# A change to a kernel

A Trainium2 kernel in Tile for eight cores. Each change is traced through the code before it is run; then its result is given, and at the end why.

## The inputs

From the reference program:

~~~python
kernel_name = 'mk_seq_postln_d1_jaxref_r4_360aa1'
_drawn_inputs = setup_float32
def setup_float32(seed: int=0):
    np.random.seed(seed)
    _w = jnp.asarray
    def _L0_attn_setup():
        import math
        import jax, jax.numpy as jnp
        import numpy as np
        EPS_SUM = 1e-07
        EPS_NORM = 1e-12
        def _l2norm(x, axis):
            n = jnp.sqrt(jnp.sum(x * x, axis=axis, keepdims=True))
            return x / jnp.maximum(n, EPS_NORM)
        key = jax.random.key(0)
        ks = jax.random.split(key, 5)
        b, N, C = (4, 1024, 256)
        x = jax.random.normal(ks[0], (b, N, C), dtype=jnp.float32)
        Wqkv = jax.random.normal(ks[1], (C, 3 * C), dtype=jnp.float32) / math.sqrt(C)
        bqkv = jax.random.normal(ks[2], (3 * C,), dtype=jnp.float32) * 0.01
        Wln = jax.random.normal(ks[3], (C, C), dtype=jnp.float32) / math.sqrt(C)
        bln = jax.random.normal(ks[4], (C,), dtype=jnp.float32) * 0.01
        return {'x': x, 'Wqkv': Wqkv, 'bqkv': bqkv, 'Wln': Wln, 'bln': bln}
    _L0_attn_in = _L0_attn_setup()
    def _L0_ffn_setup():
        import jax, jax.numpy as jnp
        import numpy as np
        B, S, D = (4, 1024, 256)
        E, H = (16, 128)
        key = jax.random.key(0)
        k0, k1, k2, k3 = jax.random.split(key, 4)
        std = 1.0 / np.sqrt(D)
        input_tensor = jax.random.normal(k0, (B, S, D), dtype=jnp.float32)
        expert_sel = jax.random.normal(k1, (E, D), dtype=jnp.float32) * std
        keys = jax.random.normal(k2, (E, D, H), dtype=jnp.float32) * std
        values = jax.random.normal(k3, (E, H, D), dtype=jnp.float32) * (1.0 / np.sqrt(E * H))
        return {'input_tensor': input_tensor, 'expert_sel': expert_sel, 'keys': keys, 'values': values}
    _L0_ffn_in = _L0_ffn_setup()
    _d = {'L0_attn_x': _L0_attn_in['x'], 'L0_attn_Wqkv': _L0_attn_in['Wqkv'], 'L0_attn_bqkv': _L0_attn_in['bqkv'], 'L0_attn_Wln': _L0_attn_in['Wln'], 'L0_attn_bln': _L0_attn_in['bln'], 'L0_ffn_expert_sel': _L0_ffn_in['expert_sel'], 'L0_ffn_keys': _L0_ffn_in['keys'], 'L0_ffn_values': _L0_ffn_in['values']}
    _x0 = _d['L0_attn_x']
    _d['L0_attn_x'] = jax.random.normal(jax.random.fold_in(jax.random.key(0), 1), (8, 1024, 256), dtype=_x0.dtype)
    del _x0
    return _d
def setup_float32(seed=0):
    import zlib
    import numpy as np
    out = dict(_drawn_inputs(seed))
    spreads = {}
    factors = {'L0_attn_bln': 8.0}
    for name, (base, spread) in spreads.items():
        noise = np.random.default_rng([zlib.crc32(name.encode()), seed]).standard_normal(out[name].shape)
        drawn = base * np.exp(spread * noise) if base else spread * noise
        out[name] = jnp.asarray(drawn.astype(out[name].dtype))
    for name, factor in factors.items():
        out[name] = (out[name] * factor).astype(out[name].dtype)
    return out
def setup_inputs():
    return {k: jnp.asarray(v).astype(jnp.bfloat16) for k, v in setup_float32(0).items()}
~~~

## The kernel

This version passes the check below. Lines that stand in the diff are not repeated here, as marked.

~~~python
import concourse.bass as bass
import concourse.tile as tile
from concourse import mybir
from concourse.libnrt import PhysicalAddress, logical_to_physical_core_id
from concourse.replica_groups import get_dma_mask_from_physical
P = 128
N = 1024
# ... lines 8 to 14 stand in the diff
ALU = mybir.AluOpType
def input_shard_spec():
    return {"L0_attn_x": (("core_a", "core_b", "hbm"), None, None)}
def _phys(arm, rank):
    base = arm.logical - arm.logical % 8
    return logical_to_physical_core_id(base + rank, arm.node_id_4, trn_type="TRN2")
def kernel(tc, ins, outs):
    nc = tc.nc
    x = ins["L0_attn_x"]
    wqkv = ins["L0_attn_Wqkv"]
    bqkv = ins["L0_attn_bqkv"]
    wln = ins["L0_attn_Wln"]
    bln = ins["L0_attn_bln"]
    esel = ins["L0_ffn_expert_sel"]
    keys = ins["L0_ffn_keys"]
    values = ins["L0_ffn_values"]
# ... lines 31 to 142 stand in the diff
            nc.scalar.activation(out=k2[:], in_=ps[:], func=ACT.Square, accum_out=s[:])
            b = wk.tile([P, 1], FP, name="kb")
            nc.vector.tensor_scalar(out=b[:], in0=s[:], scalar1=1e-7, scalar2=None, op0=ALU.add)
# ... lines 146 to 310 stand in the diff
~~~

## The check

Each version is built for the chip and then run in the instruction-level simulator with its race detector on. The run must end, and the outputs must be finite and agree with the reference within bounds. A version can fail by a data race, a semaphore race, a deadlock, NaN or inf, wrong values, a read of memory that it has not written, or a refusal by the build. The simulator fills memory that was never written with NaN and refuses most reads of bytes that still belong to an earlier tile. Tile gives a tile its slot at its first write; tiles of one tag take their slots in the order in which the code first writes them, while other ready work may be reordered; a deadlock over slots is found when the kernel is built. The race detector takes semaphore waits and drains, with what follows from them, as order. Queue order serves between TensorE's matmuls and transposes, except in the row-tile case below; on another engine it does not order a compute instruction's write after an earlier compute instruction's read, whatever the distance. It also counts as data races, when nothing orders them, two engines on one PSUM bank and 32-partition quadrant, reads included; two matmuls from different row tiles of one tiling mode into one bank and quadrant; and two Pool instructions in which different Q7 cores both read or both write the same 16 partitions, the cores being counted from each operand's start partition. A wait on an engine's compute instruction covers its earlier compute instructions. Most reads of SBUF or PSUM bytes last written under another tensor's name are refused, padding included.

## Change 1, to the kernel above

~~~diff
--- before.py
+++ after.py
@@ -8,7 +8,8 @@
 C = 256
 T = N // P
 E = 16
-NPIECE = 4
+G = 4
+PIECES = ((0, 2), (2, 2), (4, 2), (6, 1), (7, 1))
 BF = mybir.dt.bfloat16
 FP = mybir.dt.float32
 ACT = mybir.ActivationFunctionType
@@ -31,112 +32,103 @@
     out = outs[0]
     with (
         tc.sbuf_pool(name="cst", bufs=1) as cst,
-        tc.sbuf_pool(name="wk", bufs=3) as wk,
+        tc.sbuf_pool(name="wk", bufs=8) as wk,
         tc.psum_pool(name="pb", bufs=4) as pb,
         tc.tile_pool(name="dr", bufs=1, space=bass.MemoryType.DRAM) as dr,
     ):
-        x_sb = cst.tile([P, T, C], BF, name="x_sb")
-        w_sb = cst.tile([P, 2, 768], BF, name="w_sb")
+        x_sb = [cst.tile([P, 2, C], BF, name=f"x_sb{g}") for g in range(G)]
+        wq_sb = cst.tile([P, 2, C], BF, name="wq_sb")
+        wk_sb = cst.tile([P, 2, C], BF, name="wk_sb")
+        wv_sb = cst.tile([P, 2, C], BF, name="wv_sb")
         wln_sb = cst.tile([P, 2, C], BF, name="wln_sb")
-        brow = cst.tile([P, 768], BF, name="brow")
+        brow = cst.tile([P, 512], BF, name="brow")
         browc = cst.tile([P, 512], BF, name="browc")
         bvcol = cst.tile([P, 2], BF, name="bvcol")
         blnb = cst.tile([P, C], BF, name="blnb")
         es_sb = cst.tile([P, C], BF, name="es_sb")
-        keys_sb = cst.tile([P, E, 2, P], BF, name="keys_sb")
-        val_sb = cst.tile([P, E, C], BF, name="val_sb")
-        nc.vector.memset(browc[:], 0.0)
-        nc.vector.memset(es_sb[:], 0.0)
-        xv_ = x[0].rearrange("(p t) c -> p t c", t=T)
-        for j in range(2):
-            nc.sync.dma_start(out=x_sb[:, 4 * j:4 * j + 4, :], in_=xv_[:, 4 * j:4 * j + 4, :])
-        nc.scalar.dma_start(out=w_sb[:], in_=wqkv[:, :].rearrange("(p k) n -> p k n", k=2))
-        nc.scalar.dma_start(out=wln_sb[:], in_=wln[:, :].rearrange("(p k) n -> p k n", k=2))
-        nc.sync.dma_start(out=brow[0:1, :], in_=bqkv[:].rearrange("(o n) -> o n", o=1))
-        nc.sync.dma_start(out=bvcol[:], in_=bqkv[512:768].rearrange("(p k) -> p k", k=2))
-        nc.sync.dma_start(out=blnb[:], in_=bln[:].rearrange("(o n) -> o n", o=1).to_broadcast([P, C]))
+        keys_sb = [cst.tile([P, 4, 2, P], BF, name=f"keys_sb{j}") for j in range(4)]
+        val_sb = [cst.tile([P, 4, C], BF, name=f"val_sb{j}") for j in range(4)]
+        xd = x[0].rearrange("(p t) c -> p t c", t=T)
+        wd = wqkv[:, :].rearrange("(p k) n -> p k n", k=2)
+        kd = keys[:, :, :].rearrange("e (p k) h -> p e k h", k=2)
+        vd = values[:, :, :].rearrange("e h d -> h e d")
+        nc.scalar.dma_start(out=wk_sb[:], in_=wd[:, :, C:2 * C])
+        nc.sync.dma_start(out=x_sb[0][:], in_=xd[:, 0:2, :])
+        nc.sync.dma_start(out=x_sb[1][:], in_=xd[:, 2:4, :])
+        nc.scalar.dma_start(out=brow[0:1, :], in_=bqkv[0:512].rearrange("(o n) -> o n", o=1))
+        nc.gpsimd.dma_start(out=bvcol[:], in_=bqkv[512:768].rearrange("(p k) -> p k", k=2))
+        nc.gpsimd.dma_start(out=blnb[:], in_=bln[:].rearrange("(o n) -> o n", o=1).to_broadcast([P, C]))
+        nc.sync.dma_start(out=wv_sb[:], in_=wd[:, :, 2 * C:3 * C])
+        nc.sync.dma_start(out=wln_sb[:], in_=wln[:, :].rearrange("(p k) n -> p k n", k=2))
+        nc.sync.dma_start(out=x_sb[2][:], in_=xd[:, 4:6, :])
+        nc.sync.dma_start(out=x_sb[3][:], in_=xd[:, 6:8, :])
+        nc.sync.dma_start(out=wq_sb[:], in_=wd[:, :, 0:C])
         nc.sync.dma_start(out=es_sb[0:E, :], in_=esel[:, :])
-        kv_ = keys[:, :, :].rearrange("e (p k) h -> p e k h", k=2)
-        vv_ = values[:, :, :].rearrange("e h d -> h e d")
         for j in range(4):
-            nc.sync.dma_start(out=keys_sb[:, 4 * j:4 * j + 4], in_=kv_[:, 4 * j:4 * j + 4])
+            nc.sync.dma_start(out=keys_sb[j][:], in_=kd[:, 4 * j:4 * j + 4])
         for j in range(4):
-            nc.sync.dma_start(out=val_sb[:, 4 * j:4 * j + 4], in_=vv_[:, 4 * j:4 * j + 4])
+            nc.sync.dma_start(out=val_sb[j][:], in_=vd[:, 4 * j:4 * j + 4])
         ident = cst.tile([P, P], BF, name="ident")
         nc.gpsimd.memset(ident[:], 0.0)
         nc.gpsimd.affine_select(out=ident[:], in_=ident[:], compare_op=ALU.not_equal, fill=1.0,
                                 base=0, pattern=[[-1, P]], channel_multiplier=1)
+        row0 = cst.tile([P, P], BF, name="row0")
+        nc.vector.memset(browc[:], 0.0)
+        nc.vector.memset(row0[:], 0.0)
+        nc.vector.memset(row0[0:1, :], 1.0)
         ones = cst.tile([P, 1], BF, name="ones")
-        nc.gpsimd.memset(ones[:], 1.0)
-        row0 = cst.tile([P, P], BF, name="row0")
-        nc.gpsimd.memset(row0[:], 0.0)
-        nc.gpsimd.memset(row0[0:1, :], 1.0)
+        nc.vector.memset(ones[:], 1.0)
+        nc.vector.memset(es_sb[:], 0.0)
         eps5 = cst.tile([P, 1], FP, name="eps5")
-        nc.gpsimd.memset(eps5[:], 1e-5)
-        mhalf = cst.tile([P, 1], FP, name="mhalf")
-        nc.gpsimd.memset(mhalf[:], -0.5)
-        wsum = cst.tile([P, 2, 2], FP, name="wsum")
-        wqk = cst.tile([P, 2, 512], BF, name="wqk")
-        nc.vector.reduce_sum(out=wsum[:], in_=w_sb[:, :, 0:512].rearrange("p k (g c) -> p k g c", g=2),
-                             axis=mybir.AxisListType.X)
-        nc.vector.tensor_scalar(out=wsum[:], in0=wsum[:], scalar1=1.0 / C, scalar2=None, op0=ALU.mult)
-        for k in range(2):
-            for g in range(2):
-                nc.vector.tensor_scalar(out=wqk[:, k, g * C:(g + 1) * C], in0=w_sb[:, k, g * C:(g + 1) * C],
-                                        scalar1=wsum[:, k, g:g + 1], scalar2=None, op0=ALU.subtract)
-        bsum = cst.tile([1, 2], FP, name="bsum")
-        nc.vector.reduce_sum(out=bsum[:], in_=brow[0:1, 0:512].rearrange("p (g c) -> p g c", g=2),
-                             axis=mybir.AxisListType.X)
-        nc.vector.tensor_scalar(out=bsum[:], in0=bsum[:], scalar1=1.0 / C, scalar2=None, op0=ALU.mult)
-        for g in range(2):
-            nc.vector.tensor_scalar(out=browc[0:1, g * C:(g + 1) * C], in0=brow[0:1, g * C:(g + 1) * C],
-                                    scalar1=bsum[:, g:g + 1], scalar2=None, op0=ALU.subtract)
-        bvrep = cst.tile([P, 2, P], BF, name="bvrep")
-        nc.vector.tensor_copy(out=bvrep[:], in_=bvcol[:].unsqueeze(2).to_broadcast([P, 2, P]))
-        xb = cst.tile([P, T, C], FP, name="xb")
-        for t in range(T):
-            nc.gpsimd.tensor_tensor(out=xb[:, t, :], in0=x_sb[:, t, :], in1=blnb[:], op=ALU.add)
-        xT = cst.tile([P, 2, N], BF, name="xT")
-        for g in range(2):
+        nc.vector.memset(eps5[:], 1e-5)
+        mhalf = cst.tile([P, 2], FP, name="mhalf")
+        nc.vector.memset(mhalf[:], -0.5)
+        selp = [cst.tile([P, P], BF, name=f"selp{g}") for g in range(G)]
+        for g in range(G):
+            nc.gpsimd.memset(selp[g][:], 0.0)
+        dum = cst.tile([P, 2], FP, name="dum")
+        nc.scalar.activation(out=dum[:, 0:1], in_=eps5[:], func=ACT.Sqrt)
+        junk = cst.tile([P, C], BF, name="junk")
+        def center(dst, src, name, on_act):
+            sm = cst.tile([P, 2], FP, name=f"{name}_sum")
+            if on_act:
+                for k in range(2):
+                    nc.scalar.activation(out=junk[:], in_=src[:, k, :], func=ACT.Identity, accum_out=sm[:, k:k + 1])
+            else:
+                nc.vector.reduce_sum(out=sm[:], in_=src[:], axis=mybir.AxisListType.X)
+            nc.vector.tensor_scalar(out=sm[:], in0=sm[:], scalar1=1.0 / C, scalar2=None, op0=ALU.mult)
+            for k in range(2):
+                nc.vector.tensor_scalar(out=dst[:, k, :], in0=src[:, k, :], scalar1=sm[:, k:k + 1], scalar2=None,
+                                        op0=ALU.subtract)
+        def center_row(g):
+            sl = slice(g * C, (g + 1) * C)
+            sm = cst.tile([1, 1], FP, name=f"brow_sum{g}")
+            nc.vector.reduce_sum(out=sm[:], in_=brow[0:1, sl], axis=mybir.AxisListType.X)
+            nc.vector.tensor_scalar(out=sm[:], in0=sm[:], scalar1=1.0 / C, scalar2=None, op0=ALU.mult)
+            nc.vector.tensor_scalar(out=browc[0:1, sl], in0=brow[0:1, sl], scalar1=sm[:], scalar2=None,
+                                    op0=ALU.subtract)
+        wkc = cst.tile([P, 2, C], BF, name="wkc")
+        wqc = cst.tile([P, 2, C], BF, name="wqc")
+        xT = [cst.tile([P, 2, 512], BF, name=f"xT{h}") for h in range(2)]
+        def xtrans(h):
             ps = pb.tile([P, 2, 512], BF, name="psT", tag="tr", bufs=2)
             for tt in range(4):
                 for k in range(2):
-                    nc.tensor.transpose(ps[:, k, tt * P:(tt + 1) * P], x_sb[:, 4 * g + tt, k::2], ident[:])
-            nc.vector.tensor_copy(out=xT[:, :, g * 512:(g + 1) * 512], in_=ps[:])
-        psb = pb.tile([P, 2], FP, name="psb", tag="big", bufs=4)
-        for cb in range(2):
-            nc.tensor.matmul(psb[:, cb:cb + 1], browc[:, cb * P:(cb + 1) * P], row0[:, 0:1],
-                             start=True, stop=True)
-        bq = cst.tile([P, 2], FP, name="bq")
-        nc.vector.tensor_copy(out=bq[:], in_=psb[:])
-        pst = pb.tile([P, 2, C], BF, name="pst", tag="tr", bufs=2)
-        for kj in range(2):
-            for ki in range(2):
-                nc.tensor.transpose(pst[:, kj, ki * P:(ki + 1) * P], w_sb[:, ki, 512 + kj:768:2], ident[:])
-        wvT = cst.tile([P, 2, C], BF, name="wvT")
-        nc.vector.tensor_copy(out=wvT[:], in_=pst[:])
-        wvp = cst.tile([P, 2, C], BF, name="wvp")
-        for ki in range(2):
-            psw = pb.tile([P, C], FP, name="psw", tag="big", bufs=4)
-            for kj in range(2):
-                nc.tensor.matmul(psw[:], wvT[:, kj, ki * P:(ki + 1) * P], wln_sb[:, kj, :],
-                                 start=kj == 0, stop=kj == 1)
-            nc.vector.tensor_copy(out=wvp[:, ki, :], in_=psw[:])
-        bvb = cst.tile([P, C], FP, name="bvb")
-        psv = pb.tile([P, C], FP, name="psv", tag="big", bufs=4)
-        for kj in range(2):
-            nc.tensor.matmul(psv[:], bvrep[:, kj, :], wln_sb[:, kj, :], start=kj == 0, stop=kj == 1)
-        nc.vector.tensor_copy(out=bvb[:], in_=psv[:])
+                    nc.tensor.transpose(ps[:, k, tt * P:(tt + 1) * P], x_sb[2 * h + tt // 2][:, tt % 2, k::2],
+                                        ident[:])
+            nc.vector.tensor_copy(out=xT[h][:, 0, :], in_=ps[:, 0, :])
+            nc.scalar.copy(out=xT[h][:, 1, :], in_=ps[:, 1, :])
         k2n = cst.tile([P, T, C], BF, name="k2n")
         k4n = cst.tile([P, T, C], BF, name="k4n")
         vb = cst.tile([P, T, C], BF, name="vb")
+        xb = cst.tile([P, T, C], FP, name="xb")
         xv = cst.tile([P, T, C], FP, name="xv")
-        pskv = [pb.tile([P, C], FP, name=f"pskv{i}", tag=f"acc{i}", bufs=1) for i in range(2)]
-        psks = pb.tile([P, 2], FP, name="psks", tag="tr", bufs=2)
+        def xt(t, k):
+            return xT[t // 4][:, k, (t % 4) * P:(t % 4 + 1) * P]
         def kstage(t):
             ps = pb.tile([P, C], FP, name="psk", tag="big", bufs=4)
             for k in range(2):
-                nc.tensor.matmul(ps[:], xT[:, k, t * P:(t + 1) * P], wqk[:, k, C:2 * C], start=k == 0, stop=False)
+                nc.tensor.matmul(ps[:], xt(t, k), wkc[:, k, :], start=k == 0, stop=False)
             nc.tensor.matmul(ps[:], row0[:], browc[:, C:2 * C], start=False, stop=True)
             k2 = wk.tile([P, C], BF, name="k2")
             s = wk.tile([P, 1], FP, name="ks")
@@ -146,165 +138,285 @@
             nc.vector.reciprocal(out=b[:], in_=b[:])
             nc.vector.tensor_scalar(out=k2n[:, t, :], in0=k2[:], scalar1=b[:], scalar2=None, op0=ALU.mult)
             nc.scalar.activation(out=k4n[:, t, :], in_=k2n[:, t, :], func=ACT.Square)
+        bvb = cst.tile([P, C], FP, name="bvb")
+        wvp = cst.tile([P, 2, C], BF, name="wvp")
         def vstage(t):
             ps = pb.tile([P, C], FP, name="psvv", tag="big", bufs=4)
             for k in range(2):
-                nc.tensor.matmul(ps[:], xT[:, k, t * P:(t + 1) * P], wvp[:, k, :], start=k == 0, stop=k == 1)
+                nc.tensor.matmul(ps[:], xt(t, k), wvp[:, k, :], start=k == 0, stop=k == 1)
             nc.vector.tensor_tensor(out=vb[:, t, :], in0=ps[:], in1=bvb[:], op=ALU.add)
             nc.gpsimd.tensor_tensor(out=xv[:, t, :], in0=vb[:, t, :], in1=xb[:, t, :], op=ALU.add)
+        def xbstage(t):
+            nc.gpsimd.tensor_tensor(out=xb[:, t, :], in0=x_sb[t // 2][:, t % 2, :], in1=blnb[:], op=ALU.add)
+        center(wkc, wk_sb, "wk", True)
+        xtrans(0)
+        center_row(1)
+        kstage(0)
+        kstage(1)
+        pst = pb.tile([P, 2, C], BF, name="pst", tag="tr", bufs=2)
+        for kj in range(2):
+            for ki in range(2):
+                nc.tensor.transpose(pst[:, kj, ki * P:(ki + 1) * P], wv_sb[:, ki, kj::2], ident[:])
+        wvT = cst.tile([P, 2, C], BF, name="wvT")
+        nc.vector.tensor_copy(out=wvT[:], in_=pst[:])
+        kstage(2)
+        kstage(3)
+        for ki in range(2):
+            psw = pb.tile([P, C], FP, name="psw", tag="big", bufs=4)
+            for kj in range(2):
+                nc.tensor.matmul(psw[:], wvT[:, kj, ki * P:(ki + 1) * P], wln_sb[:, kj, :],
+                                 start=kj == 0, stop=kj == 1)
+            nc.vector.tensor_copy(out=wvp[:, ki, :], in_=psw[:])
+        bvrep = cst.tile([P, 2, P], BF, name="bvrep")
+        nc.gpsimd.tensor_copy(out=bvrep[:], in_=bvcol[:].unsqueeze(2).to_broadcast([P, 2, P]))
+        psv = pb.tile([P, C], FP, name="psv", tag="big", bufs=4)
+        for kj in range(2):
+            nc.tensor.matmul(psv[:], bvrep[:, kj, :], wln_sb[:, kj, :], start=kj == 0, stop=kj == 1)
+        nc.vector.tensor_copy(out=bvb[:], in_=psv[:])
+        for t in range(T):
+            xbstage(t)
+        xtrans(1)
+        center(wqc, wq_sb, "wq", False)
+        center_row(0)
+        psb = pb.tile([P, 2], FP, name="psb", tag="big", bufs=4)
+        for cb in range(2):
+            nc.tensor.matmul(psb[:, cb:cb + 1], browc[:, cb * P:(cb + 1) * P], row0[:, 0:1],
+                             start=True, stop=True)
+        bq = cst.tile([P, 2], FP, name="bq")
+        nc.vector.tensor_copy(out=bq[:], in_=psb[:])
+        pskv = [pb.tile([P, C], FP, name=f"pskv{i}", tag=f"acc{i}", bufs=1) for i in range(2)]
+        psks = pb.tile([P, 2], FP, name="psks", tag="tr", bufs=2)
         def kvstage(t):
             for cb in range(2):
                 nc.tensor.matmul(pskv[cb][:], k2n[:, t, cb * P:(cb + 1) * P], vb[:, t, :],
                                  start=t == 0, stop=t == T - 1)
+        def ksstage(t):
             for cb in range(2):
                 nc.tensor.matmul(psks[:, cb:cb + 1], k4n[:, t, cb * P:(cb + 1) * P], ones[:],
                                  start=t == 0 and cb == 0, stop=t == T - 1 and cb == 1, skip_group_check=True)
-        for t in range(T):
-            kstage(t)
-            vstage(t)
-            if t >= 2:
-                kvstage(t - 2)
-        q2T = cst.tile([P, 2, N], BF, name="q2T")
-        q4T = cst.tile([P, 2, N], BF, name="q4T")
-        def qstage(h):
-            for cb in range(2):
-                ps = pb.tile([P, 512], FP, name="psq", tag="big", bufs=4)
-                for k in range(2):
-                    nc.tensor.matmul(ps[:], wqk[:, k, cb * P:(cb + 1) * P], xT[:, k, h * 512:(h + 1) * 512],
-                                     start=k == 0, stop=k == 1)
-                nc.scalar.activation(out=q2T[:, cb, h * 512:(h + 1) * 512], in_=ps[:], func=ACT.Square,
-                                     bias=bq[:, cb:cb + 1])
-            sl = slice(h * 512, (h + 1) * 512)
-            nc.vector.tensor_tensor(out=q4T[:, :, sl], in0=q2T[:, :, sl], in1=q2T[:, :, sl], op=ALU.mult)
+        q2T = [cst.tile([P, 2, 512], BF, name=f"q2T{h}") for h in range(2)]
+        q4T = [cst.tile([P, 2, 512], BF, name=f"q4T{h}") for h in range(2)]
+        def qstage(h, cb):
+            ps = pb.tile([P, 512], FP, name="psq", tag="big", bufs=4)
+            for k in range(2):
+                nc.tensor.matmul(ps[:], wqc[:, k, cb * P:(cb + 1) * P], xT[h][:, k, :], start=k == 0, stop=k == 1)
+            nc.scalar.activation(out=q2T[h][:, cb, :], in_=ps[:], func=ACT.Square, bias=bq[:, cb:cb + 1])
+            nc.vector.tensor_tensor(out=q4T[h][:, cb, :], in0=q2T[h][:, cb, :], in1=q2T[h][:, cb, :], op=ALU.mult)
         alpha = cst.tile([P, T], FP, name="alpha")
         def astage(h):
             ps = pb.tile([P, 4], FP, name="ps4", tag="tr", bufs=2)
             for tt in range(4):
-                t = 4 * h + tt
                 for cb in range(2):
-                    nc.tensor.matmul(ps[:, tt:tt + 1], q4T[:, cb, t * P:(t + 1) * P], ones[:],
+                    nc.tensor.matmul(ps[:, tt:tt + 1], q4T[h][:, cb, tt * P:(tt + 1) * P], ones[:],
                                      start=cb == 0, stop=cb == 1)
             a = alpha[:, 4 * h:4 * h + 4]
             nc.scalar.activation(out=a, in_=ps[:], func=ACT.Sqrt)
             nc.vector.tensor_scalar(out=a, in0=a, scalar1=1e-19, scalar2=None, op0=ALU.max)
             nc.vector.reciprocal(out=a, in_=a)
-        qstage(0)
-        kvstage(T - 2)
-        kvstage(T - 1)
+        vstage(0)
+        kstage(4)
+        kvstage(0)
+        ksstage(0)
+        vstage(1)
+        kstage(5)
+        kvstage(1)
+        ksstage(1)
+        vstage(2)
+        kstage(6)
+        kvstage(2)
+        ksstage(2)
+        vstage(3)
+        kstage(7)
+        kvstage(3)
+        ksstage(3)
+        qstage(0, 0)
+        vstage(4)
+        ksstage(4)
+        ksstage(5)
+        kvstage(4)
+        qstage(0, 1)
+        vstage(5)
+        ksstage(6)
+        ksstage(7)
         gam = cst.tile([P, 2], FP, name="gam")
         nc.scalar.activation(out=gam[:], in_=psks[:], func=ACT.Sqrt)
         nc.vector.tensor_scalar(out=gam[:], in0=gam[:], scalar1=1e-12, scalar2=32.0, op0=ALU.max, op1=ALU.mult)
         nc.vector.reciprocal(out=gam[:], in_=gam[:])
+        kvstage(5)
+        vstage(6)
+        kvstage(6)
+        vstage(7)
+        qstage(1, 0)
+        kvstage(7)
+        astage(0)
         kvs = cst.tile([P, 2, C], BF, name="kvs")
-        for cb in range(2):
-            nc.scalar.activation(out=kvs[:, cb, :], in_=pskv[cb][:], func=ACT.Identity, scale=gam[:, cb:cb + 1])
-        astage(0)
-        qstage(1)
-        x1 = cst.tile([P, T, C], BF, name="x1")
-        x1T = cst.tile([P, 2, N], BF, name="x1T")
-        def ln1(t):
-            ps = pb.tile([P, C], FP, name="pst2", tag="big", bufs=4)
-            for cb in range(2):
-                nc.tensor.matmul(ps[:], q2T[:, cb, t * P:(t + 1) * P], kvs[:, cb, :], start=cb == 0, stop=cb == 1)
-            r = wk.tile([P, C], FP, name="r")
-            nc.vector.scalar_tensor_tensor(out=r[:], in0=ps[:], scalar=alpha[:, t:t + 1], in1=xv[:, t, :],
+        nc.scalar.activation(out=kvs[:, 0, :], in_=pskv[0][:], func=ACT.Identity, scale=gam[:, 0:1])
+        nc.vector.tensor_scalar(out=kvs[:, 1, :], in0=pskv[1][:], scalar1=gam[:, 1:2], scalar2=None, op0=ALU.mult)
+        qstage(1, 1)
+        r16 = cst.tile([P, T, C], BF, name="r16")
+        rs = cst.tile([P, T], FP, name="rs")
+        rT = [cst.tile([P, 2, 2 * P], BF, name=f"rT{g}") for g in range(G)]
+        def t2stage(g):
+            ps = pb.tile([P, 2, C], FP, name="pst2", tag="big", bufs=4)
+            for i in range(2):
+                t = 2 * g + i
+                for cb in range(2):
+                    nc.tensor.matmul(ps[:, i, :], q2T[t // 4][:, cb, (t % 4) * P:(t % 4 + 1) * P], kvs[:, cb, :],
+                                     start=cb == 0, stop=cb == 1)
+            for i in range(2):
+                t = 2 * g + i
+                r = wk.tile([P, C], FP, name="r")
+                m = wk.tile([P, 1], FP, name="m")
+                nc.vector.scalar_tensor_tensor(out=r[:], in0=ps[:, i, :], scalar=alpha[:, t:t + 1],
+                                               in1=xv[:, t, :], op0=ALU.mult, op1=ALU.add, accum_out=m[:])
+                nc.vector.tensor_scalar(out=m[:], in0=m[:], scalar1=-1.0 / C, scalar2=None, op0=ALU.mult)
+                if i == 0:
+                    nc.vector.tensor_scalar(out=r16[:, t, :], in0=r[:], scalar1=m[:], scalar2=None, op0=ALU.add)
+                else:
+                    nc.scalar.activation(out=r16[:, t, :], in_=r[:], func=ACT.Identity, bias=m[:])
+        def rtrans(g):
+            ps = pb.tile([P, 2, 2 * P], BF, name="psT2", tag="tr", bufs=2)
+            for i in range(2):
+                for k in range(2):
+                    nc.tensor.transpose(ps[:, k, i * P:(i + 1) * P], r16[:, 2 * g + i, k::2], ident[:])
+            nc.vector.tensor_copy(out=rT[g][:], in_=ps[:])
+        def rstat(g):
+            mv = wk.tile([P, 2, 2], FP, name="mv")
+            for i in range(2):
+                st = wk.tile([P, 6], FP, name="st")
+                nc.vector.bn_stats(out=st[:], in_=r16[:, 2 * g + i, :])
+                nc.vector.bn_aggr(out=mv[:, i, :], in_=st[:])
+            a = rs[:, 2 * g:2 * g + 2]
+            nc.vector.tensor_scalar(out=a, in0=mv[:, :, 1], scalar1=1e-5, scalar2=None, op0=ALU.add)
+            nc.gpsimd.tensor_tensor(out=a, in0=a, in1=mhalf[:], op=ALU.pow)
+        esT = cst.tile([P, 2, P], BF, name="esT")
+        def esstage():
+            pse = pb.tile([P, 2, P], BF, name="pse", tag="tr", bufs=2)
+            for k in range(2):
+                nc.tensor.transpose(pse[:, k, :], es_sb[:, k::2], ident[:])
+            nc.vector.tensor_copy(out=esT[:], in_=pse[:])
+        seld = [dr.tile([E, 2, P], BF, name=f"seld{g}") for g in range(G)]
+        selB = [cst.tile([P, E, 2 * P], BF, name=f"selB{g}") for g in range(G)]
+        def selstage(g):
+            ps = pb.tile([P, 2, E], FP, name="psl", tag="tr", bufs=2)
+            for i in range(2):
+                for k in range(2):
+                    nc.tensor.matmul(ps[:, i, :], rT[g][:, k, i * P:(i + 1) * P], esT[:, k, 0:E],
+                                     start=k == 0, stop=k == 1)
+            sg = wk.tile([P, 2, E], FP, name="sg")
+            for i in range(2):
+                t = 2 * g + i
+                nc.scalar.activation(out=sg[:, i, :], in_=ps[:, i, :], func=ACT.Sigmoid, scale=rs[:, t:t + 1])
+            for i in range(2):
+                t = 2 * g + i
+                nc.vector.tensor_scalar(out=selp[g][:, i * E:(i + 1) * E], in0=sg[:, i, :], scalar1=rs[:, t:t + 1],
+                                        scalar2=None, op0=ALU.mult)
+            psx = pb.tile([P, P], BF, name="psx", tag="tr", bufs=2)
+            nc.tensor.transpose(psx[:], selp[g][:], ident[:])
+            selT = wk.tile([2 * E, P], BF, name="selT")
+            nc.vector.tensor_copy(out=selT[:], in_=psx[0:2 * E, :])
+            for i in range(2):
+                nc.sync.dma_start(out=seld[g][:, i, :], in_=selT[i * E:(i + 1) * E, :])
+            for j in range(4):
+                src = seld[g][4 * j:4 * j + 4].rearrange("(o e) i n -> o e (i n)", o=1)
+                nc.sync.dma_start(out=selB[g][:, 4 * j:4 * j + 4, :], in_=src.to_broadcast([P, 4, 2 * P]))
+        hs = [cst.tile([P, E, 2 * P], BF, name=f"hs{g}") for g in range(G)]
+        def ffn1(g, j):
+            ps = pb.tile([P, 2, 2 * P], FP, name="psf", tag="big", bufs=4)
+            for i in range(2):
+                e = 2 * j + i
+                for k in range(2):
+                    nc.tensor.matmul(ps[:, i, :], keys_sb[e // 4][:, e % 4, k, :], rT[g][:, k, :],
+                                     start=k == 0, stop=k == 1)
+            sl = slice(2 * j, 2 * j + 2)
+            nc.scalar.activation(out=hs[g][:, sl, :], in_=ps[:], func=ACT.Relu)
+            nc.vector.tensor_tensor(out=hs[g][:, sl, :], in0=hs[g][:, sl, :], in1=selB[g][:, sl, :], op=ALU.mult)
+        o_sb = [cst.tile([P, n, C], BF, name=f"o{p}") for p, (_, n) in enumerate(PIECES)]
+        def ffn2mm(ps, t, e):
+            g, i = divmod(t, 2)
+            nc.tensor.matmul(ps[:], hs[g][:, e, i * P:(i + 1) * P], val_sb[e // 4][:, e % 4, :],
+                             start=e == 0, stop=e == E - 1)
+        def ln2(ps, t):
+            p = min(t // 2, 3) if t < 7 else 4
+            y = wk.tile([P, C], FP, name="y", bufs=4)
+            nc.vector.scalar_tensor_tensor(out=y[:], in0=r16[:, t, :], scalar=rs[:, t:t + 1], in1=ps[:],
                                            op0=ALU.mult, op1=ALU.add)
-            st = wk.tile([P, 6], FP, name="st")
-            mv = wk.tile([P, 2], FP, name="mv")
-            nc.vector.bn_stats(out=st[:], in_=r[:])
+            st = wk.tile([P, 6], FP, name="st2")
+            mv = wk.tile([P, 2], FP, name="mv2")
+            nc.vector.bn_stats(out=st[:], in_=y[:])
             nc.vector.bn_aggr(out=mv[:], in_=st[:])
-            rs = wk.tile([P, 1], FP, name="rs")
-            nc.gpsimd.tensor_tensor(out=rs[:], in0=mv[:, 1:2], in1=eps5[:], op=ALU.add)
-            nc.gpsimd.tensor_tensor(out=rs[:], in0=rs[:], in1=mhalf[:], op=ALU.pow)
-            nc.vector.tensor_scalar(out=x1[:, t, :], in0=r[:], scalar1=mv[:, 0:1], scalar2=rs[:],
-                                    op0=ALU.subtract, op1=ALU.mult)
-        def x1t(h):
-            ps = pb.tile([P, 2, 512], BF, name="psT2", tag="tr", bufs=2)
-            for tt in range(4):
-                for k in range(2):
-                    nc.tensor.transpose(ps[:, k, tt * P:(tt + 1) * P], x1[:, 4 * h + tt, k::2], ident[:])
-            nc.scalar.copy(out=x1T[:, :, h * 512:(h + 1) * 512], in_=ps[:])
-        pse = pb.tile([P, 2, P], BF, name="pse", tag="tr", bufs=2)
-        for k in range(2):
-            nc.tensor.transpose(pse[:, k, :], es_sb[:, k::2], ident[:])
-        esT = cst.tile([P, 2, P], BF, name="esT")
-        nc.vector.tensor_copy(out=esT[:], in_=pse[:])
-        seld = [dr.tile([E, 512], BF, name=f"seld{h}") for h in range(2)]
-        selB = [cst.tile([P, E, 512], BF, name=f"selB{h}") for h in range(2)]
-        def selstage(h):
-            ps = pb.tile([P, 512], FP, name="psl", tag="tr", bufs=2)
-            for k in range(2):
-                nc.tensor.matmul(ps[:], esT[:, k, :], x1T[:, k, h * 512:(h + 1) * 512], start=k == 0, stop=k == 1)
-            sel = wk.tile([E, 512], BF, name="sel")
-            nc.scalar.activation(out=sel[:], in_=ps[0:E, :], func=ACT.Sigmoid)
-            nc.sync.dma_start(out=seld[h][:], in_=sel[:])
-            for j in range(4):
-                src = seld[h][4 * j:4 * j + 4, :].rearrange("(o e) n -> o e n", o=1).to_broadcast([P, 4, 512])
-                nc.sync.dma_start(out=selB[h][:, 4 * j:4 * j + 4, :], in_=src)
-        hs = [cst.tile([P, E, 512], BF, name=f"hs{h}") for h in range(2)]
-        def ffn1(h, e):
-            ps = pb.tile([P, 512], FP, name="psf", tag="big", bufs=4)
-            for k in range(2):
-                nc.tensor.matmul(ps[:], keys_sb[:, e, k, :], x1T[:, k, h * 512:(h + 1) * 512],
-                                 start=k == 0, stop=k == 1)
-            hr = wk.tile([P, 512], BF, name="hr", bufs=12)
-            nc.scalar.activation(out=hr[:], in_=ps[:], func=ACT.Relu)
-            nc.vector.tensor_tensor(out=hs[h][:, e, :], in0=hr[:], in1=selB[h][:, e, :], op=ALU.mult)
-        o_sb = [cst.tile([P, 2, C], BF, name=f"o{p}") for p in range(NPIECE)]
-        def ffn2(h, tt):
-            t = 4 * h + tt
-            ps = pb.tile([P, C], FP, name="pso", tag=f"acc{tt % 2}", bufs=1)
-            for e in range(E):
-                nc.tensor.matmul(ps[:], hs[h][:, e, tt * P:(tt + 1) * P], val_sb[:, e, :],
-                                 start=e == 0, stop=e == E - 1)
-            r = wk.tile([P, C], FP, name="r")
-            nc.vector.tensor_tensor(out=r[:], in0=ps[:], in1=x1[:, t, :], op=ALU.add)
-            st = wk.tile([P, 6], FP, name="st")
-            mv = wk.tile([P, 2], FP, name="mv")
-            nc.vector.bn_stats(out=st[:], in_=r[:])
-            nc.vector.bn_aggr(out=mv[:], in_=st[:])
-            rs = wk.tile([P, 1], FP, name="rs")
-            nc.scalar.activation(out=rs[:], in_=mv[:, 1:2], func=ACT.Sqrt, bias=eps5[:])
-            nc.vector.reciprocal(out=rs[:], in_=rs[:])
-            nc.vector.tensor_scalar(out=o_sb[t // 2][:, t % 2, :], in0=r[:], scalar1=mv[:, 0:1], scalar2=rs[:],
-                                    op0=ALU.subtract, op1=ALU.mult)
-        for t in range(4):
-            ln1(t)
-        x1t(0)
+            sd = wk.tile([P, 1], FP, name="sd")
+            nc.scalar.activation(out=sd[:], in_=mv[:, 1:2], func=ACT.Sqrt, bias=eps5[:])
+            nc.vector.reciprocal(out=sd[:], in_=sd[:])
+            nc.vector.tensor_scalar(out=o_sb[p][:, t - PIECES[p][0], :], in0=y[:], scalar1=mv[:, 0:1],
+                                    scalar2=sd[:], op0=ALU.subtract, op1=ALU.mult)
+        def acc(t):
+            return pb.tile([P, C], FP, name="pso", tag=f"acc{t % 2}", bufs=1)
+        def both(g1, g2):
+            for i in range(2):
+                ps = acc(i)
+                for j in range(4):
+                    ffn1(g1, 4 * i + j)
+                    for e in range(4 * j, 4 * j + 4):
+                        ffn2mm(ps, 2 * g2 + i, e)
+                ln2(ps, 2 * g2 + i)
+        def only2(g2):
+            for i in range(2):
+                ps = acc(i)
+                for e in range(E):
+                    ffn2mm(ps, 2 * g2 + i, e)
+                ln2(ps, 2 * g2 + i)
+        t2stage(0)
+        t2stage(1)
+        rtrans(0)
+        astage(1)
+        nc.scalar.activation(out=dum[:, 1:2], in_=eps5[:], func=ACT.Sigmoid)
+        esstage()
+        rstat(0)
+        t2stage(2)
+        for j in range(2):
+            ffn1(0, j)
+        rtrans(1)
         selstage(0)
-        astage(1)
-        for t in range(4, 8):
-            ln1(t)
-        for e in range(E):
-            ffn1(0, e)
-        x1t(1)
+        rstat(1)
+        t2stage(3)
+        for j in range(2, 5):
+            ffn1(0, j)
         selstage(1)
-        for tt in range(4):
-            for e in range(4 * tt, 4 * tt + 4):
-                ffn1(1, e)
-            ffn2(0, tt)
-        for tt in range(4):
-            ffn2(1, tt)
-        recv = [cst.tile([P, 7, 2 * C], BF, name=f"recv{p}") for p in range(NPIECE)]
+        rtrans(2)
+        rstat(2)
+        for j in range(5, 8):
+            ffn1(0, j)
+        rtrans(3)
+        selstage(2)
+        rstat(3)
+        for j in range(8):
+            ffn1(1, j)
+        selstage(3)
+        both(2, 0)
+        only2(1)
+        both(3, 2)
+        only2(3)
+        recv = [cst.tile([P, 7, n * C], BF, name=f"recv{p}") for p, (_, n) in enumerate(PIECES)]
         ov = out[:, :, :].rearrange("r (p t) c -> p r t c", t=T)
         with tc.collective(replica_groups=[list(range(8))], shared_outs=[r[:] for r in recv],
-                           sems=NPIECE) as cc:
+                           sems=len(PIECES)) as cc:
             for arm in tc.SwitchCoreId([mybir.EngineType.Pool, mybir.EngineType.SP]):
                 rank = arm.logical % 8
                 if rank == 0:
                     me = arm.pa.phys
                     inc = sum(bin(get_dma_mask_from_physical(_phys(arm, r), me)).count("1") for r in range(1, 8))
                     cc.wait_entry_barrier(synchronizes=[r[:] for r in recv])
-                    for p in range(NPIECE):
-                        nc.sync.dma_start(out=ov[:, 0, 2 * p:2 * p + 2, :], in_=o_sb[p][:])
+                    for p, (t0, n) in enumerate(PIECES):
+                        nc.sync.dma_start(out=ov[:, 0, t0:t0 + n, :], in_=o_sb[p][:])
                         cc.wait_inc(cc.sems[p], inc, acquire=[recv[p][:]])
-                        nc.sync.dma_start(out=ov[:, 1:8, 2 * p:2 * p + 2, :].rearrange("p r t c -> p r (t c)"),
+                        nc.sync.dma_start(out=ov[:, 1:8, t0:t0 + n, :].rearrange("p r t c -> p r (t c)"),
                                           in_=recv[p][:])
                 else:
                     dst = _phys(arm, 0)
                     pa = PhysicalAddress.from_phys(dst, node_id=arm.node_id_4)
                     mask = get_dma_mask_from_physical(arm.pa.phys, dst)
-                    for p in range(NPIECE):
+                    for p in range(len(PIECES)):
                         cc.remote_dma(recv[p][:, rank - 1, :], o_sb[p][:].rearrange("p t c -> p (t c)"),
                                       remote_sem=cc.sems[p], pid=pa.pnc, routing_id=pa.rid,
                                       dma_engine_mask=mask)
~~~

### Trace

1. Hunks in the diff's order.
 - Constants: `NPIECE` goes; `G = 4` and `PIECES` of five entries arrive.
 - Loads: `x_sb`, the weights, `keys_sb`, `val_sb` are split by name. DMAs spread over SP, ACT and Pool queues, and the memsets of `browc` and `es_sb` move below the loads.
 - Constants and centering: `selp`, `dum`, `junk`, `center`, `center_row`; `xT` becomes two tiles.
 - K/V/Q: new interleaving of `kstage`, `vstage`, `kvstage`, `ksstage`, `qstage`; PSUM tags `big` 4, `tr` 2, `acc0`, `acc1`.
 - LN1 folded: `r16`, `rs`, `rT`; selection per pair `g` with `seld`, `selB`; `hs` per `g`.
 - FFN: two experts per `psf`; `both`, `only2`; `ln2`.
 - Collective: five receive tiles and `len(PIECES)` semaphores.

2. PIECES. (0,2),(2,2),(4,2),(6,1),(7,1) cover t = 0..7 once. `p = min(t // 2, 3) if t < 7 else 4` gives 0,0,1,1,2,2,3,4, and `t - PIECES[p][0]` gives 0,1,0,1,0,1,0,0, within each `o_sb[p]`. `recv[p]` holds `n*C` columns, matching `"p t c -> p (t c)"`. Each piece has its own semaphore and the wait is on `inc` over seven senders, so no two pieces share a count. Closed.

3. Split loads. `xt(t,k)` reads `xT[t//4]`, and the transposes for h, tt read `x_sb[2*h + tt//2][:, tt%2, k::2]`, i.e. t = 4h+tt; for h=1, tt=3 this is `x_sb[3][:,1]`, row t=7. `wk_sb`, `wv_sb`, `wq_sb` take columns 256:512, 512:768 and 0:256. The stride-2 channel split agrees with `"(p k) n -> p k n"`. `brow` is filled and read in row 0 only.

4. Order of memset against load. `browc` is memset, then only `center_row` writes its row 0; the rows read by `row0[:]` matmuls are all written. For `es_sb` the new order is
 `nc.sync.dma_start(out=es_sb[0:E, :], in_=esel[:, :])`
 and, further down,
 `nc.vector.memset(es_sb[:], 0.0)`.
 In the old code the memset came first and the DMA then filled rows 0..15. Does the later memset erase the expert selectors? It covers all 128 partitions, rows 0..15 included. Tile records write-after-write dependencies in traced order, so the memset waits for the DMA and lands second. No later line writes `es_sb`. The tile is all zeros when `esstage` reads it. This is no race, since the order is kept; it is the wrong order.

5. Consequence. `nc.tensor.transpose(pse[:, k, :], es_sb[:, k::2], ident[:])` gives zeros, so `esT` is zero. In `selstage` the matmuls of `rT[g]` with `esT[:, k, 0:E]` give 0 for every token and expert. `func=ACT.Sigmoid, scale=rs[...]` then gives 0.5 everywhere, and `selp` holds 0.5·rs instead of sigmoid(logit)·rs. Every value is finite.

6. Size of the error. `expert_sel` has standard deviation 1/sqrt(256) and the normalized row has variance about 1, so the logits have variance about 1. Sigmoid then departs from 0.5 by about 0.2 rms. Hidden relu squares average about 0.5, the values have variance 1/2048, and 16·128 = 2048 terms are summed: the error has variance about 0.5·0.04 = 0.02, or 0.14 rms, in a sum whose residual part has variance about 1. After the last norm the output is off by about 0.13 rms, with many larger elements. This is far beyond bf16 rounding, which is under one percent.

7. PSUM space and slots. Tiles `psT` [2,512] bf16, `pst2` [2,256] fp32 and `psf` [2,256] fp32 are 2 KiB each, one bank; 4+2+1+1 = 8 banks. First writes in `tr` run psT, pst, psT, psks, ps4, psT2, ps4, pse, then psT2 and psl/psx. `psks` stays live from `ksstage(0)` to `gam`, and no `tr` tile is first written in between; ps4(0) takes the other slot. `pskv` in `acc0`/`acc1` is released by `kvs` before `both(2, 0)` writes `pso`. No cycle appears.

8. Accumulation flags. `psks` has `start` only at t=0, cb=0; the second column finds its bits cleared and overwrites, as the Trainium skill's PSUM page allows for disjoint columns. In `pst2`, `psl` and `psf`, group i=0 finishes before i=1 starts; the second start clears bits, not data. Tokens t run 0..7 in order in both `kvstage` and `ksstage`, so start and stop fall first and last.

9. Two engines on one bank. `xtrans` reads `ps[:, 0, :]` on VectorE and `ps[:, 1, :]` on ScalarE, same bank and quadrants. The Trainium skill's PSUM page counts even read against read as a collision. Tile tracks overlap by bank within a tensor and serializes the two engines. The `kvs` pair reads `pskv[0]` and `pskv[1]`, which are different banks. Closed.

10. SBUF sum per partition. Loads and small constants about 29,722; `wkc`, `wqc` and `xT` 6,144; `k2n`, `k4n`, `vb` 12,288; `xb`, `xv` 16,384; `bvb`, `wvp`, `wvT`, `bvrep` 3,584; `q2T`, `q4T` 8,192; `kvs` 1,024; `r16`, `rT` 8,192; `esT` 512; `selB` and `hs` 65,536; `o_sb` 4,096; `recv` 28,672. That is about 184,500 with scalars. Pool `wk` adds k2 4,096, r 8,192, y 4,096, selT 2,048, sg 1,024 and about 700 of small tiles: about 204,700. The Trainium skill's SBUF page leaves about 208 KiB, 212,992 bytes. It fits, with 8 KiB for padding.

11. LN1 folding and the rest. `r16` is centered by `m`; relu and the bias-free products scale by positive `rs`, so relu(keys·r16)·sel·rs equals the normalized form, and `ln2` multiplies `r16` by `rs`. `selp[g]` is fully memset before its 32 columns are written, and `selT` rows 0..31 are read as 16+16. `seld` halves are both written before `selB` reads. `alpha[:, 4:8]` comes from `astage(1)`, before `t2stage(2)`. Pool operands (`bvrep`, `xb`, `xv`, `rs`) are all in SBUF. The `accum_out` of `scalar_tensor_tensor` is a VectorE form whose builder rules are not printed; no refusal follows from the printed lines.

12. Weighing. No slot cycle, unordered access or unwritten read was found. The memset of `es_sb` after its DMA is certain on every schedule, because the dependency enforces it, and replaces every gate by 0.5. The forecast is a run that ends with finite outputs that disagree with the reference.

Verdict before the run: it gives wrong values (chance of passing: 4 in 100).

### Result

The version read memory that it had not written, or went out of bounds.

~~~text
concourse.bass_interp.WorkerFailure: Worker process crashed during simulation: 1 (exit code 1), 2 (exit code 1), 3 (exit code 1), 4 (exit code 1), 5 (exit code 1), 6 (exit code 1), 7 (exit code 1), 8 (exit code 1)
Worker 1 raised RuntimeError: Attempt to read data for sbuf tensor selB0_485 (id: 94) accessed memory that's uninitialized
(The other workers' errors are in this exception's `raised`, and on stderr.)
~~~

## Trying a fix

Every worker crashed; the message printed for worker 1 names `selB0_485`, the gate tile `selB[0]`, as read uninitialized. Its only writer is the broadcast DMA in `selstage(0)`, its only reader the multiply in `ffn1(0, j)`. The new schedule calls `ffn1(0, 0)` and `ffn1(0, 1)`, then `rtrans(1)`, then `selstage(0)`. Tile takes dependencies in traced order, so experts 0 to 3 are multiplied with no writer to wait for, and the DMA becomes a write after the read. A repair can trace `selstage(0)` before that loop; its inputs `rT[0]`, `esT` and `rs[:, 0:2]` are ready there, and the split `ffn1` groups stay. Groups 1 to 3 are ordered rightly. The same kind of slip, a write traced on the wrong side, is `es_sb`'s memset after its load: it erases the selectors and must precede the DMA.

~~~diff
--- before.py
+++ after.py
@@ -64,4 +64,5 @@
         nc.sync.dma_start(out=x_sb[3][:], in_=xd[:, 6:8, :])
         nc.sync.dma_start(out=wq_sb[:], in_=wd[:, :, 0:C])
+        nc.vector.memset(es_sb[:], 0.0)
         nc.sync.dma_start(out=es_sb[0:E, :], in_=esel[:, :])
         for j in range(4):
@@ -79,5 +80,4 @@
         ones = cst.tile([P, 1], BF, name="ones")
         nc.vector.memset(ones[:], 1.0)
-        nc.vector.memset(es_sb[:], 0.0)
         eps5 = cst.tile([P, 1], FP, name="eps5")
         nc.vector.memset(eps5[:], 1e-5)
@@ -375,8 +375,8 @@
         rstat(0)
         t2stage(2)
+        selstage(0)
         for j in range(2):
             ffn1(0, j)
         rtrans(1)
-        selstage(0)
         rstat(1)
         t2stage(3)
~~~

Each multiply by `selB[0]` now follows its broadcast DMA, and the selectors survive because the load overwrites rows 0 to 15 after the memset. In tag `tr` the first writes become `pse`, `psl`, `psx`, then `psT2` of `rtrans(1)`; none of these holds a slot while waiting for a later one, and no bytes are added. What remains is a numeric fault in the folded norm or an `accum_out` rule that the crash hid; both look unlikely. Chance of passing: 85 in 100.

The patched version passed the check.

The pass confirms that both patched orders hold: the gates are read after the broadcasts, and the outputs agree with the reference; the patched version was not run on a chip. The patch cures the fault. The hunk for `es_sb` was not tested alone. The cause speaks of "the broadcast DMA", but `selstage(0)` issues four. Given up is the place of two `ffn1` groups ahead of the selection; moving the multiply out of `ffn1`, to after `selstage(0)`, would keep it.

## Why change 1 failed

The deciding rule is the check's refusal of unwritten reads: a write traced after a read waits for that read, so no reordering can put it first. Before the change, `selstage(0)` stood ahead of every `ffn1(0, e)`, which protected the multiply. A chip would be harmed too: by the code, the product takes whatever SBUF holds, so tokens of pair 0 get arbitrary gates for experts 0 to 3 (not run).

The trace in hindsight. Step 12 says "No slot cycle, unordered access or unwritten read was found", but no step set the calls of `ffn1` against those of `selstage`. For `selB`, step 11 looked only inside `selstage`: "`seld` halves are both written before `selB` reads". Expanding the body of `ffn1` at its first calls, with `in1=selB[g][:, sl, :]`, would have shown the read first.

Steps 4 and 5 found a second, real fault in the memset of `es_sb`. The simulator stopped on the other fault, so the wrong values it would give were never run. The patched version has the memset just before the load. Step 12's claim that this fault "replaces every gate by 0.5" does not hold for experts 0 to 3 of pair 0, whose gates come from unwritten bytes. Its forecast of "a run that ends with finite outputs" is false too, since an unwritten read stops the run before any output is compared.

To carry over. When a change reorders calls of stage functions in Tile, expand each call where it stands and check that every tile it reads was written by an earlier traced line, because a later write is ordered after that read.
